# Finer interleaving of the TensorE attention loop: maximum, score and value-weighting matmuls issued in smaller pieces

A Trainium2 kernel in raw Bass, reviewed for correctness before it was run.

## The reference

~~~python
import numpy as np
import jax
import jax.numpy as jnp
def _softmax(x, axis=-1):
    return jax.nn.softmax(x, axis=axis)
def _gelu(x):
    return jax.nn.gelu(x, approximate=True)
def _silu(x):
    return jax.nn.silu(x)
def _sigmoid(x):
    return jax.nn.sigmoid(x)
def _layernorm(x, axis=-1, eps=1e-05):
    m = jnp.mean(x, axis=axis, keepdims=True)
    v = jnp.var(x, axis=axis, keepdims=True)
    return (x - m) / jnp.sqrt(v + eps)
def _scatter_add(tgt, idx, src, axis=0):
    return tgt.at[idx].add(src)
def _segment_sum(src, seg, n):
    return jax.ops.segment_sum(src, seg, n)
kernel_name = 'mk_flamingo_gated_d2_seqx_r4_0fbf85'
def setup_inputs(seed: int=0):
    np.random.seed(seed)
    _w = jnp.asarray
    def _rec_inputs():
        import jax
        import jax.numpy as jnp
        _rk = jax.random.key(seed)
        x = 7.22e-05 + 1 * jax.random.normal(jax.random.fold_in(_rk, 1), (4, 512, 256), jnp.float32)
        _lenS = 512 - jax.random.randint(jax.random.fold_in(_rk, 7), (4,), 0, max(1, 512 // 4) + 1, jnp.int32)
        _lenS2 = 512 - jax.random.randint(jax.random.fold_in(_rk, 8), (4,), 0, max(1, 512 // 4) + 1, jnp.int32)
        _ctx_1024P = jax.random.normal(jax.random.fold_in(_rk, 11), (4, 16, 256), jnp.float32)
        _ctx_1024c = jax.random.dirichlet(jax.random.fold_in(_rk, 511), 0.3 * jnp.ones((16,), jnp.float32), (4, 512))
        _ctx_1024t = jnp.einsum('bsk,bkd->bsd', _ctx_1024c, _ctx_1024P)
        _ctx_1024t = _ctx_1024t * jax.lax.rsqrt(jnp.mean(jnp.square(_ctx_1024t)) + 1e-12) * 0.953939
        ctx_1024 = 4.13588e-05 + 0.999923 * (_ctx_1024t + 0.3 * jax.random.normal(jax.random.fold_in(_rk, 611), (4, 512, 256), jnp.float32))
        _g = jax.random.normal(jax.random.fold_in(_rk, 9001), (2, 2), jnp.float32)
        _g = jnp.sign(_g) * jnp.maximum(jnp.abs(_g), 1.0) + (_g == 0) * 1.0
        g_xattn = _g[0]
        g_ffn = _g[1]
        return (x, ctx_1024, g_xattn, g_ffn)
    x, ctx_1024, g_xattn, g_ffn = _rec_inputs()
    def _L0_xattn_setup():
        import jax, jax.numpy as jnp
        import numpy as np
        import math
        D_MODEL = 256
        N_HEADS = 16
        D_K = D_MODEL // N_HEADS
        B, L = (4, 512)
        def _heads(x):
            b, l, _ = x.shape
            return x.reshape(b, l, N_HEADS, D_K).transpose(0, 2, 1, 3)
        key = jax.random.key(seed)
        ks = jax.random.split(key, 11)
        s = 1.0 / math.sqrt(D_MODEL)
        inp = {'queries': jax.random.normal(ks[0], (B, L, D_MODEL), jnp.float32), 'keys': jax.random.normal(ks[1], (B, L, D_MODEL), jnp.float32), 'values': jax.random.normal(ks[2], (B, L, D_MODEL), jnp.float32), 'Wq': jax.random.normal(ks[3], (D_MODEL, D_MODEL), jnp.float32) * s, 'bq': jax.random.normal(ks[4], (D_MODEL,), jnp.float32) * s, 'Wk': jax.random.normal(ks[5], (D_MODEL, D_MODEL), jnp.float32) * s, 'bk': jax.random.normal(ks[6], (D_MODEL,), jnp.float32) * s, 'Wv': jax.random.normal(ks[7], (D_MODEL, D_MODEL), jnp.float32) * s, 'bv': jax.random.normal(ks[8], (D_MODEL,), jnp.float32) * s, 'Wo': jax.random.normal(ks[9], (D_MODEL, D_MODEL), jnp.float32) * s, 'bo': jax.random.normal(ks[10], (D_MODEL,), jnp.float32) * s}
        return inp
    _L0_xattn_all = _L0_xattn_setup()
    _L0_xattn_in = {k: v for k, v in _L0_xattn_all.items() if k in ('Wq', 'bq', 'Wk', 'bk', 'Wv', 'bv', 'Wo', 'bo')}
    del _L0_xattn_all
    def _L0_ffn_setup():
        import jax, jax.numpy as jnp
        import numpy as np
        EPS = 1e-05
        def _quantize(W):
            gamma = jnp.mean(jnp.abs(W))
            return jnp.clip(jnp.round(W / (gamma + EPS)), -1.0, 1.0)
        key = jax.random.key(seed)
        k_x, k_w1, k_b1, k_w2, k_b2 = jax.random.split(key, 5)
        n_embd = 256
        d_ff = 4 * n_embd
        B, S = (4, 1024)
        bound1 = 1.0 / np.sqrt(n_embd)
        bound2 = 1.0 / np.sqrt(d_ff)
        x = jax.random.normal(k_x, (B, S, n_embd), dtype=jnp.float32)
        W1 = jax.random.uniform(k_w1, (d_ff, n_embd), jnp.float32, -bound1, bound1)
        b1 = jax.random.uniform(k_b1, (d_ff,), jnp.float32, -bound1, bound1)
        W2 = jax.random.uniform(k_w2, (n_embd, d_ff), jnp.float32, -bound2, bound2)
        b2 = jax.random.uniform(k_b2, (n_embd,), jnp.float32, -bound2, bound2)
        return {'x': x, 'W1': W1, 'b1': b1, 'W2': W2, 'b2': b2}
    _L0_ffn_all = _L0_ffn_setup()
    _L0_ffn_in = {k: v for k, v in _L0_ffn_all.items() if k in ('W1', 'b1', 'W2', 'b2')}
    del _L0_ffn_all
    def _L1_xattn_setup():
        import jax, jax.numpy as jnp
        import numpy as np
        BETA = 256
        NUM_HEADS = 16
        NORM = (BETA // NUM_HEADS) ** (-0.5)
        key = jax.random.key(seed)
        ks = jax.random.split(key, 6)
        B, N = (4, 512)
        D_in_q = D_in_k = D_in_v = 256
        D_out_k = D_out_v = 256
        q = jax.random.normal(ks[0], (B, N, D_in_q), dtype=jnp.float32)
        k = jax.random.normal(ks[1], (B, N, D_in_k), dtype=jnp.float32)
        v = jax.random.normal(ks[2], (B, N, D_in_v), dtype=jnp.float32)
        Wq = jax.random.normal(ks[3], (D_out_k, D_in_q), dtype=jnp.float32) * D_in_q ** (-0.5)
        Wk = jax.random.normal(ks[4], (D_out_k, D_in_k), dtype=jnp.float32) * D_in_k ** (-0.5)
        Wv = jax.random.normal(ks[5], (D_out_v, D_in_v), dtype=jnp.float32) * D_in_v ** (-0.5)
        return {'q': q, 'k': k, 'v': v, 'Wq': Wq, 'Wk': Wk, 'Wv': Wv}
    _L1_xattn_all = _L1_xattn_setup()
    _L1_xattn_in = {k: v for k, v in _L1_xattn_all.items() if k in ('Wq', 'Wk', 'Wv')}
    del _L1_xattn_all
    def _L1_ffn_setup():
        import jax, jax.numpy as jnp
        import numpy as np
        H = 256
        I = 1024
        E = 4
        LN_EPS = 1e-12
        def _layer_norm(x, gamma, beta, eps=LN_EPS):
            mu = jnp.mean(x, axis=-1, keepdims=True)
            var = jnp.mean(jnp.square(x - mu), axis=-1, keepdims=True)
            return (x - mu) * jax.lax.rsqrt(var + eps) * gamma + beta
        key = jax.random.key(seed)
        ks = jax.random.split(key, 8)
        B, S = (4, 128)
        scale = 0.02
        return {'hidden_states': jax.random.normal(ks[0], (B, S, H), jnp.float32), 'W_router': jax.random.normal(ks[1], (H, E), jnp.float32) * scale, 'W1': jax.random.normal(ks[2], (E, H, I), jnp.float32) * scale, 'b1': jax.random.normal(ks[3], (E, I), jnp.float32) * scale, 'Wo': jax.random.normal(ks[4], (I, H), jnp.float32) * scale, 'bo': jax.random.normal(ks[5], (H,), jnp.float32) * scale, 'ln_gamma': jnp.ones((H,), jnp.float32), 'ln_beta': jnp.zeros((H,), jnp.float32)}
    _L1_ffn_all = _L1_ffn_setup()
    _L1_ffn_in = {k: v for k, v in _L1_ffn_all.items() if k in ('W_router', 'W1', 'b1', 'Wo', 'bo', 'ln_gamma', 'ln_beta')}
    del _L1_ffn_all
    return {'x': x, 'ctx_1024': ctx_1024, 'g_xattn': g_xattn, 'g_ffn': g_ffn, 'L0_xattn_Wq': _L0_xattn_in['Wq'], 'L0_xattn_bq': _L0_xattn_in['bq'], 'L0_xattn_Wk': _L0_xattn_in['Wk'], 'L0_xattn_bk': _L0_xattn_in['bk'], 'L0_xattn_Wv': _L0_xattn_in['Wv'], 'L0_xattn_bv': _L0_xattn_in['bv'], 'L0_xattn_Wo': _L0_xattn_in['Wo'], 'L0_xattn_bo': _L0_xattn_in['bo'], 'L0_ffn_W1': _L0_ffn_in['W1'], 'L0_ffn_b1': _L0_ffn_in['b1'], 'L0_ffn_W2': _L0_ffn_in['W2'], 'L0_ffn_b2': _L0_ffn_in['b2'], 'L1_xattn_Wq': _L1_xattn_in['Wq'], 'L1_xattn_Wk': _L1_xattn_in['Wk'], 'L1_xattn_Wv': _L1_xattn_in['Wv'], 'L1_ffn_W_router': _L1_ffn_in['W_router'], 'L1_ffn_W1': _L1_ffn_in['W1'], 'L1_ffn_b1': _L1_ffn_in['b1'], 'L1_ffn_Wo': _L1_ffn_in['Wo'], 'L1_ffn_bo': _L1_ffn_in['bo'], 'L1_ffn_ln_gamma': _L1_ffn_in['ln_gamma'], 'L1_ffn_ln_beta': _L1_ffn_in['ln_beta']}
def reference(x, ctx_1024, g_xattn, g_ffn, L0_xattn_Wq, L0_xattn_bq, L0_xattn_Wk, L0_xattn_bk, L0_xattn_Wv, L0_xattn_bv, L0_xattn_Wo, L0_xattn_bo, L0_ffn_W1, L0_ffn_b1, L0_ffn_W2, L0_ffn_b2, L1_xattn_Wq, L1_xattn_Wk, L1_xattn_Wv, L1_ffn_W_router, L1_ffn_W1, L1_ffn_b1, L1_ffn_Wo, L1_ffn_bo, L1_ffn_ln_gamma, L1_ffn_ln_beta):
    import jax
    import jax.numpy as jnp
    def _L0_xattn_ref(queries, keys, values, Wq, bq, Wk, bk, Wv, bv, Wo, bo):
        import jax, jax.numpy as jnp
        import numpy as np
        import math
        D_MODEL = 256
        N_HEADS = 16
        D_K = D_MODEL // N_HEADS
        B, L = (4, 512)
        def _heads(x):
            b, l, _ = x.shape
            return x.reshape(b, l, N_HEADS, D_K).transpose(0, 2, 1, 3)
        Q = _heads(queries @ Wq.T + bq)
        K = _heads(keys @ Wk.T + bk)
        V = _heads(values @ Wv.T + bv)
        scores = jnp.einsum('bhqd,bhkd->bhqk', Q, K) / math.sqrt(D_K)
        t = jnp.arange(L, dtype=scores.dtype)
        time_bias = -0.1 * jnp.abs(t[None, :] - t[:, None])
        attn = jax.nn.softmax(scores + time_bias[None, None], axis=-1)
        out = jnp.einsum('bhqk,bhkd->bhqd', attn, V)
        out = out.transpose(0, 2, 1, 3).reshape(queries.shape[0], L, D_MODEL)
        return out @ Wo.T + bo
    def _L0_ffn_ref(x, W1, b1, W2, b2):
        import jax, jax.numpy as jnp
        import numpy as np
        EPS = 1e-05
        def _quantize(W):
            gamma = jnp.mean(jnp.abs(W))
            return jnp.clip(jnp.round(W / (gamma + EPS)), -1.0, 1.0)
        Wq1 = _quantize(W1)
        Wq2 = _quantize(W2)
        h = jax.nn.relu(jnp.einsum('bsd,fd->bsf', x, Wq1) + b1)
        out = jnp.einsum('bsf,df->bsd', h, Wq2) + b2
        return out
    def _L1_xattn_ref(q, k, v, Wq, Wk, Wv):
        import jax, jax.numpy as jnp
        import numpy as np
        BETA = 256
        NUM_HEADS = 16
        NORM = (BETA // NUM_HEADS) ** (-0.5)
        qp = jax.nn.relu(jnp.einsum('bnd,od->bno', q, Wq))
        kp = jax.nn.relu(jnp.einsum('bnd,od->bno', k, Wk))
        vp = jax.nn.relu(jnp.einsum('bnd,od->bno', v, Wv))
        B, N, D = qp.shape
        dh = D // NUM_HEADS
        qh = qp.reshape(B, N, NUM_HEADS, dh)
        kh = kp.reshape(B, N, NUM_HEADS, dh)
        vh = vp.reshape(B, N, NUM_HEADS, vp.shape[-1] // NUM_HEADS)
        E = NORM * jnp.einsum('bqhd,bkhd->bhqk', qh, kh)
        A = jax.nn.softmax(E, axis=-1)
        out = jnp.einsum('bhqk,bkhd->bqhd', A, vh)
        return out.reshape(B, N, -1)
    def _L1_ffn_ref(hidden_states, W_router, W1, b1, Wo, bo, ln_gamma, ln_beta):
        import jax, jax.numpy as jnp
        import numpy as np
        H = 256
        I = 1024
        E = 4
        LN_EPS = 1e-12
        def _layer_norm(x, gamma, beta, eps=LN_EPS):
            mu = jnp.mean(x, axis=-1, keepdims=True)
            var = jnp.mean(jnp.square(x - mu), axis=-1, keepdims=True)
            return (x - mu) * jax.lax.rsqrt(var + eps) * gamma + beta
        B, S, _ = hidden_states.shape
        x = hidden_states.reshape(-1, H)
        logits = x @ W_router
        expert_idx = jnp.argmax(logits, axis=-1)
        h = jnp.einsum('th,ehi->tei', x, W1) + b1
        h = jax.nn.gelu(h, approximate=False)
        onehot = jax.nn.one_hot(expert_idx, E, dtype=x.dtype)
        intermediate = jnp.einsum('te,tei->ti', onehot, h)
        y = intermediate @ Wo + bo + x
        y = _layer_norm(y, ln_gamma, ln_beta)
        return y.reshape(B, S, H)
    x = x + jnp.tanh(g_xattn[0]) * _L0_xattn_ref(_layernorm(x, axis=-1), ctx_1024, ctx_1024, L0_xattn_Wq, L0_xattn_bq, L0_xattn_Wk, L0_xattn_bk, L0_xattn_Wv, L0_xattn_bv, L0_xattn_Wo, L0_xattn_bo)
    x = x + jnp.tanh(g_ffn[0]) * _L0_ffn_ref(_layernorm(x, axis=-1), L0_ffn_W1, L0_ffn_b1, L0_ffn_W2, L0_ffn_b2)
    x = x + jnp.tanh(g_xattn[1]) * _L1_xattn_ref(_layernorm(x, axis=-1), ctx_1024, ctx_1024, L1_xattn_Wq, L1_xattn_Wk, L1_xattn_Wv)
    x = x + jnp.tanh(g_ffn[1]) * _L1_ffn_ref(_layernorm(x, axis=-1), L1_ffn_W_router, L1_ffn_W1, L1_ffn_b1, L1_ffn_Wo, L1_ffn_bo, L1_ffn_ln_gamma, L1_ffn_ln_beta)
    return x
_drawn_inputs = setup_inputs
def setup_inputs(seed=0):
    import zlib
    import numpy as np
    out = dict(_drawn_inputs(seed))
    spreads = {'g_ffn': (-1.0, 0.6), 'L1_ffn_ln_gamma': (1.0, 0.6), 'L1_ffn_ln_beta': (0.0, 2.0)}
    factors = {'L0_xattn_bq': 5.359,
     'L0_xattn_bk': 64.0,
     'L0_ffn_b1': 23.049,
     'L0_ffn_b2': 64.0,
     'L1_xattn_Wq': 8.0,
     'L1_xattn_Wk': 8.0,
     'L1_xattn_Wv': 8.0,
     'L1_ffn_W_router': 64.0,
     'L1_ffn_W1': 64.0,
     'L1_ffn_b1': 64.0,
     'L1_ffn_Wo': 64.0,
     'L1_ffn_bo': 64.0}
    for name, (base, spread) in spreads.items():
        noise = np.random.default_rng([zlib.crc32(name.encode()), seed]).standard_normal(out[name].shape)
        drawn = base * np.exp(spread * noise) if base else spread * noise
        out[name] = jnp.asarray(drawn.astype(out[name].dtype))
    for name, factor in factors.items():
        out[name] = (out[name] * factor).astype(out[name].dtype)
    return out
~~~

## The kernel before

This version passed the check below.

Parts that the change does not touch are left out, as marked.

~~~python
from contextlib import ExitStack
import numpy as np
import concourse.bass as bass
from concourse import mybir
ALU = mybir.AluOpType
ACT = mybir.ActivationFunctionType
AX = mybir.AxisListType.X
F32 = mybir.dt.float32
F32R = mybir.dt.float32r
BF16 = mybir.dt.bfloat16
F16 = mybir.dt.float16
P = 128
B, S, D = 4, 512, 256
T = B * S // P
QT = S // P
H, DH = 16, 16
C = D // P
FF = 1024
FC = FF // P
E = 4
HG = 4
G = B * H // HG
GB = H // HG
RING = 4
VW = 2 * DH
BLOCKS_Q = ((0, 0, 2), (2, 0, 1))
BLOCKS_K = ((0, 0, 1), (1, 0, 2))
LOADS = 2 * (len(BLOCKS_Q) + len(BLOCKS_K))
HALF = P // 2
KS = 3 * DH
MP = 2
NB = 12
PAIRS = HG // 2 * QT
BEHIND = 2
LOWS_DVE = (0, 1)
LOWS_POOL = (2, 3)
UNITS = 4
PROBS = 6
TIME_RATE = np.float32(0.1)
# ... lines 40 to 69 left out
HOT = 32 + E
PARTS = ("hi", "lo")
PRODUCTS = ((0, 0), (0, 1), (1, 0))
def gated_blocks_program(nc, a, out):
    with ExitStack() as ctx:
        def dram(name, shape, dt):
            return nc.dram_tensor(name, shape, dt, kind="Internal").ap()
        def sb(name, shape, dt=F32, scope=ctx):
            return scope.enter_context(nc.sbuf_tensor(name, shape, dt))
# ... lines 79 to 161 left out
        ps = [ctx.enter_context(nc.psum_tensor(f"ps_a{i}", [P, S], F32)) for i in range(2)]
        pw = [ctx.enter_context(nc.psum_tensor(f"ps_wide{i}", [P, 2 * S], F32)) for i in range(2)]
        po = ctx.enter_context(nc.psum_tensor("ps_out", [P, S], F32))
        pm = ctx.enter_context(nc.psum_tensor("ps_misc", [P, S], F32))
# ... lines 166 to 171 left out
        def sem(name):
            if name not in sems:
                sems[name] = ctx.enter_context(nc.semaphore(name))
            return sems[name]
        def wait(eng, s, v):
            if not isinstance(v, int) or v > 0:
                eng.wait_ge(s, v)
        loaded_keys, loaded_values, loaded_rows = sem("loaded_keys"), sem("loaded_values"), sem("loaded_rows")
        loaded_rest, loaded_att = sem("loaded_rest"), sem("loaded_att")
        N_KEYS, N_VALUES, N_ROWS, N_REST, N_ATT = 4, 2, 3, 7, 4
        block = ctx.enter_context(nc.Block())
        def part(v):
            return v.rearrange("(c p) n -> p c n", p=P)
        def slot(g, c=0):
            return ((g & (RING - 1)) * 2 + c) * S
        def maxima_items():
# ... lines 188 to 196 left out
        items = list(maxima_items())
        def item_slot(item):
            return pw[item_at[item] % 2]
        def vals_pair(i):
            b, q = divmod(2 * i, QT)
            return vals[:, q:q + 2, b * H:(b + 1) * H, 0:DH]
        def planes_left(eng, l, n):
            for i in range(UNITS):
                wait(eng, sem(f"planes_kept{l}_{i}"), 2 * 16 * ((n - i + UNITS - 1) // UNITS))
        @block.sync
        def _(sp):
            for signal, moves in (
# ... lines 209 to 211 left out
                (loaded_rows, ((x[:], a["x"].rearrange("(t p) d -> p t d", p=P)), (ident[:], a["ident"]),
                               (w_qkv["q"][:], part(a["L0_Wq"])))),
            ):
                for dst, src in moves:
                    sp.dma_start(dst, src).then_inc(signal, 16)
            for dst, src in (
                (w_o[:], part(a["L0_Wo"])), (gates_raw[:], a["gates"].partition_broadcast(P)),
                (bias_o[:], a["L0_bo"].partition_broadcast(P)), (bias_2[:], a["L0_b2"].partition_broadcast(P)),
                (b1_cols[:], a["L0_b1"]), (fixes[:], a["fixes"]), (order[:], a["order"]),
            ):
                sp.dma_start(dst, src).then_inc(loaded_rest, 16)
            for l in range(2):
# ... lines 224 to 231 left out
                def load_stacks(g):
                    for s_, stack, blocks in (("q", stack_q, BLOCKS_Q), ("k", stack_k, BLOCKS_K)):
                        for block_, plane, n in blocks:
                            src = planes_dram[l, s_][g, plane:plane + n].rearrange("n d (c i) t -> (n d) i c t", i=2)
                            for i in range(2):
                                rows = slice(HALF * i + block_ * DH, HALF * i + (block_ + n) * DH)
                                sp.dma_start(stack[rows, slot(g):slot(g) + 2 * S].bitcast(F32).rearrange("r (c t) -> r c t", t=S), src[:, i]
                                             ).then_inc(sem(f"stack_loaded{l}_{g % RING}"), 16)
                def send_maximum(g):
                    sp.wait_ge(sem(f"max_kept{l}"), g + 1)
                    for i in range(2):
                        sp.dma_start(stack_q[HALF * i + KS:HALF * i + KS + MP, slot(g):slot(g) + 2 * S].bitcast(F32),
                                     max_rows[i * MP * PAIRS:(i + 1) * MP * PAIRS, g % 2, :].bitcast(F32)
                                     ).then_inc(sem(f"max_sent{l}_{g % 2}"), 16)
                for b in range(B):
# ... lines 247 to 257 left out
                if l == 0:
                    sp.wait_ge(sem("vals_done0"), T // 2)
                    for s_ in "kvq":
                        sp.dma_start(w_qkv[s_][:], part(a[f"L1_W{s_}"])).then_inc(sem("w_layer1"), 16)
                if l == 1:
                    sp.wait_ge(sem("vals_done1"), T // 2)
                    sp.dma_start(w1_e_raw[:], a["L1_W1"].rearrange("e (c p) n -> p e c n", p=P)).then_inc(sem("w_moe"), 16)
                    for dst, src in ((w_mo_raw[:], part(a["L1_Wo"])), (w_router[:], part(a["L1_Wr"])),
                                     (bias_mo[:], a["L1_bo"].partition_broadcast(P)),
                                     (gamma[:], a["gamma"].partition_broadcast(P)), (beta[:], a["beta"].partition_broadcast(P))):
                        sp.dma_start(dst, src).then_inc(sem("w_moe"), 16)
                for g in range(G):
                    if g + 1 < G:
                        send_maximum(g + 1)
                    if g + RING < G:
                        sp.wait_ge(sem(f"scores_done{l}"), (g + 1) * QT * HG)
                        load_stacks(g + RING)
                if l == 0:
                    sp.wait_ge(sem("normalised0"), G)
                    sp.dma_start(w1_raw[:], part(a["L0_W1"])).then_inc(sem("w_ffn0"), 16)
                    sp.dma_start(w2_raw[:], part(a["L0_W2"])).then_inc(sem("w_ffn0"), 16)
            sp.wait_ge(sem("b1_cleared"), 1)
            for row in (0, 32):
# ... lines 281 to 290 left out
        def _(pe):
            mm, tr = nc.tensor.matmul, nc.tensor.transpose
            def project(l, s_, b, src):
                for c in range(C):
                    u = ((s_ == "q") * B + b) * C + c
                    wait(pe, sem("proj_high1" if (l, s_) == (1, "k") else f"planes_ready{l}"), u - 1)
                    for k in range(C):
                        last = mm(ps[u % 2][:], w_qkv[s_][:, k, c * P:(c + 1) * P],
                                  src[:, k, b * S:(b + 1) * S], start=(k == 0), stop=(k == C - 1))
                    last.then_inc(sem(f"proj_done{l}"), 1)
            def values(l, pairs=range(T // 2)):
                for v in pairs:
                    wait(pe, sem(f"vals_read{l}"), v - 3)
                    for i in range(2):
                        t = 2 * v + i
                        for k in range(C):
                            last = mm(vals_bank(v)[:, i * D:(i + 1) * D], ctxT[:, k, t * P:(t + 1) * P], w_qkv["v"][:, k, :],
                                      start=(k == 0), stop=(k == C - 1))
                    last.then_inc(sem(f"vals_done{l}"), 1)
            def turn_project(l, between=lambda: None):
                name = f"n{2 * l}"
                for b in range(B + 1):
                    if b < B:
                        pe.wait_ge(sem(f"normed{2 * l}"), QT * (b + 1))
                        turn(name, b, sem(f"turned_read_{name}"))
                    if b == 0:
                        between()
                    else:
                        pe.wait_ge(sem(f"turned_read_{name}"), C * b)
                        project(l, "q", b - 1, xT)
            def turn(name, b, read):
                for c in range(C):
                    u = b * C + c
                    wait(pe, read, u - 3)
                    for i in range(QT):
                        last = tr(wide(u)[:, i * P:(i + 1) * P], xn[:, b * QT + i, c * P:(c + 1) * P], ident[:])
                    last.then_inc(sem(f"turned_{name}"), 1)
            def attention(l):
                raw_done, max_done = sem(f"raw_done{l}"), sem(f"max_done{l}")
                normalised, max_kept = sem(f"normalised{l}"), sem(f"max_kept{l}")
                scores_done, exp_done = sem(f"scores_done{l}"), sem(f"exp_done{l}")
                probs_ready = sem("fixed") if l == 0 else exp_done
                rows = KS + MP + (NB if l == 0 else 0)
                def slot_free(item):
                    m = item_at[item]
                    if m < 2:
                        return
                    past = items[m - 2]
                    if past[0] == "pair":
                        pe.wait_ge(max_done, past[1] * PAIRS + past[2] + 1)
                    else:
                        if past[1] <= G:
                            pe.wait_ge(max_kept, past[1])
                        if past[1] >= BEHIND + 2:
                            pe.wait_ge(normalised, past[1] - BEHIND - 1)
                def for_maximum(g, p):
                    c, q = divmod(p, QT)
                    if p == 0:
                        pe.wait_ge(sem(f"stack_loaded{l}_{g % RING}"), 16 * LOADS * (g // RING + 1))
                    slot_free(("pair", g, p))
                    for i in range(2):
                        at = slice(HALF * i, HALF * i + KS)
                        mm(item_slot(("pair", g, p))[:, i * S:(i + 1) * S], stack_q[at, slot(g, c) + q * P:slot(g, c) + (q + 1) * P],
                           stack_k[at, slot(g, c):slot(g, c) + S], start=True, stop=True).then_inc(raw_done, 1)
                def turns(g):
                    slot_free(("turns", g))
                    bank = item_slot(("turns", g))
                    if g <= G:
                        pe.wait_ge(sem(f"max_split{l}"), g)
                        tr(bank[0:2 * MP * PAIRS, S:S + P], max_cols[:].bitcast(F32).rearrange("p i n c -> p (i n c)"), ident[:]
                           ).then_inc(sem(f"max_turned{l}"), 1)
                    o = g - BEHIND - 2
                    if o >= 0:
                        pe.wait_ge(sem(f"out_kept{l}"), o + 1)
                        for q in range(QT):
                            last = tr(bank[:, q * P:(q + 1) * P], out_rows[:, o % 2, q * P:(q + 1) * P], ident[:])
                        last.then_inc(sem(f"out_turned{l}"), 1)
                def scores(g, k, c):
                    if k == 0 and c == 0:
                        pe.wait_ge(sem(f"max_sent{l}_{g % 2}"), 32 * (g // 2 + 1))
                    for i in range(2):
                        n = (g * QT + k) * HG + 2 * c + i
                        wait(pe, exp_done, n - 2)
                        at = slice(HALF * i, HALF * i + rows)
                        mm(tiles_x[n % 3][:], stack_k[at, slot(g, c) + k * P:slot(g, c) + (k + 1) * P],
                           stack_q[at, slot(g, c):slot(g, c) + S], start=True, stop=True).then_inc(scores_done, 1)
                def weigh(n):
                    g, k = divmod(n, QT)
                    pe.wait_ge(probs_ready, n + 1 if l == 0 else HG * (n + 1))
                    if k == 0:
                        wait(pe, sem(f"out_kept{l}"), g)
                    for j in range(HG):
                        mm(po[32 * j:32 * j + VW, :], vals[:, k, g * HG + j, :], probs[n % PROBS][:, j, :],
                           start=(k == 0), stop=(k == QT - 1)).then_inc(sem(f"pv_done{l}"), 1)
                for p in range(PAIRS):
                    for_maximum(0, p)
                for p in range(PAIRS):
                    if p == PAIRS // 2:
                        turns(1)
                    for_maximum(1, p)
                pe.wait_ge(sem(f"rows_in{l}"), 16 * (N_ATT if l == 0 else 2))
                pe.wait_ge(sem(f"vals_read{l}"), T // 2)
                for g in range(G):
                    ahead = g + BEHIND
                    for k in range(QT):
                        for c in range(2):
                            scores(g, k, c)
                            if ahead < G:
                                for_maximum(ahead, 2 * k + c)
                        if k == 1:
                            turns(ahead)
                        if g * QT + k >= BEHIND:
                            weigh(g * QT + k - BEHIND)
                for n in range(G * QT - BEHIND, G * QT):
                    weigh(n)
                for g in range(G + BEHIND, G + BEHIND + 2):
                    turns(g)
            pe.wait_ge(loaded_keys, 16 * N_KEYS)
            for b in range(B):
                project(0, "k", b, ctxT)
                if b == 0:
                    pe.wait_ge(loaded_values, 16 * N_VALUES)
                values(0, (2 * b, 2 * b + 1))
            pe.wait_ge(loaded_rows, 16 * N_ROWS)
            pe.wait_ge(sem("vals_read0"), T // 2)
            turn_project(0)
            pe.wait_ge(sem("planes_ready0"), 2 * B * C)
            attention(0)
            def turn_n1(b):
                pe.wait_ge(sem("normed1"), QT * (b + 1))
                turn("n1", b, sem("rows0_lo"))
            pe.wait_ge(sem("exp_done0"), QT * B * H)
            pe.wait_ge(sem("w_layer1"), 16 * 3)
            pe.wait_ge(sem("normalised0"), G)
            turn("att", 0, sem("turned_read_att"))
            for b in range(B):
                project(1, "k", b, ctxT)
                pe.wait_ge(sem("turned_read_att"), C * (b + 1))
                if b == 2:
                    pe.wait_ge(sem("q_step"), 1)
                for t in range(b * QT, (b + 1) * QT):
                    wait(pe, sem("oproj_tmp"), t - 1)
                    for k in range(C):
                        last = mm((po, pm)[t % 2][:, 0:D], xT[:, k, t * P:(t + 1) * P], w_o[:, k, :],
                                  start=(k == 0), stop=(k == C - 1))
                    last.then_inc(sem("oproj_done"), 1)
                wait(pe, sem("vals_read1"), 2 * b)
                if b < B - 1:
                    turn("att", b + 1, sem("turned_read_att"))
                else:
                    turn_n1(0)
                values(1, (2 * b, 2 * b + 1))
                if b == 1:
                    pe.wait_ge(sem("oproj_tmp"), QT * (b + 1))
                    for w in range(2):
                        pe.wait_ge(sem("abs_sum"), w + 1)
                        mm(pm[:, D + w:D + w + 1], ones[:], quant[:, w:w + 1], start=True, stop=True
                           ).then_inc(sem("gamma_done"), 1)
            def up0(b, f):
                u = b * FC + f
                wait(pe, sem("hid0_high"), u - 1)
                for k in range(C):
                    for h, rows in enumerate((xT_hi, xT_lo)):
                        last = mm(ps[u % 2][:], w1_q[:, k, f * P:(f + 1) * P], rows[:, b % 2, k, :],
                                  start=(k == 0 and h == 0), stop=(k == C - 1 and h == 1))
                last.then_inc(sem("up0_done"), 1)
            def down0(b, q):
# ... lines 458 to 460 left out
                pe.wait_ge(sem("hid0_low"), (b + 1) * FC)
                wait(pe, sem("down0_tmp"), t - 1)
                for f in range(FC):
                    for h, rows in enumerate(PARTS):
                        last = mm((po, pm)[t % 2][:, 0:D], hid0[b % 2, rows][:, f, q * P:(q + 1) * P], w2_q[:, f, :],
                                  start=(f == 0 and h == 0), stop=(f == FC - 1 and h == 1))
                last.then_inc(sem("down0_done"), 1)
            pe.wait_ge(sem("vals_read1"), T // 2)
            pe.wait_ge(sem("w_quant"), 2)
            pe.wait_ge(sem("proj_high1"), B * C)
            for b in range(B):
                pe.wait_ge(sem("rows0_lo"), C * (b + 1))
                for f in range(FC):
                    up0(b, f)
                    if b > 0 and f % 2 == 1:
                        down0(b - 1, f // 2)
                    if f == 3 and b < B - 1:
                        turn_n1(b + 1)
            def last_block():
# ... lines 480 to 485 left out
            def prepare(b, step):
                if step == 0:
                    pe.wait_ge(sem("normed3"), QT * (b + 1))
                    wait(pe, sem("masked_done"), 2 * E * b)
                    for c in range(C):
                        for i in range(QT):
                            last = tr(wide(c)[:, i * P:(i + 1) * P], xn[:, b * QT + i, c * P:(c + 1) * P], ident[:])
                        last.then_inc(sem("turned_n3"), 1)
                elif step == 1:
                    pe.wait_ge(sem("x3_ready"), C * (b + 1))
                    for q in range(QT):
                        for k in range(C):
                            last = mm(wide(2)[:, q * E:(q + 1) * E], x3[:, k, q * P:(q + 1) * P], w_router[:, k, :],
                                      start=(k == 0), stop=(k == C - 1))
                    last.then_inc(sem("logits_done"), 1)
                elif step == 2:
# ... lines 502 to 504 left out
                    last.then_inc(sem("hot_turned"), 1)
                else:
                    pe.wait_ge(sem("x3_low"), C * (b + 1))
                    pe.wait_ge(sem("hot_read"), b + 1)
                    for e in range(E):
                        mm(wide(e), select[0:E, e, :], onehotT[0:E, b % 2, :], start=True, stop=True).then_inc(sem("hot_spread"), 1)
            pe.wait_ge(sem("w_moe"), 16 * 6)
            pe.wait_ge(sem("exp_done1"), QT * B * H)
# ... lines 513 to 517 left out
            for b in range(B):
                for f in range(FC):
                    u = b * FC + f
                    wait(pe, sem("hid1_high"), u - 1)
                    for i, (r, w) in enumerate(PRODUCTS):
                        if u == 0 and w == 1:
                            pe.wait_ge(sem("w1_low"), len(LOWS_POOL))
                            pe.wait_ge(sem("w1_low_dve"), len(LOWS_DVE))
                        for e in range(E):
                            if f == 0 and w == 0:
                                pe.wait_ge(sem("masked_done"), (2 * b + r) * E + e + 1)
                            for c in range(C):
                                mm(ps[u % 2][:], w1_parts[w][:, e, c, f * P:(f + 1) * P], masked[r][:, e, c, :],
                                          start=(i == 0 and e == 0 and c == 0), stop=False)
                    if u == 0:
                        pe.wait_ge(sem("b1_split"), 1)
                    mm(ps[u % 2][:], b1_parts[0:HOT, f * P:(f + 1) * P], onehotT[0:HOT, b % 2, :], start=False, stop=True
                       ).then_inc(sem("up1_done"), 1)
                    if b < B - 1 and f in (2, 3, 4):
                        prepare(b + 1, f - 2)
                if b < B - 1:
# ... lines 539 to 542 left out
                for q in range(QT):
                    t = b * QT + q
                    wait(pe, sem("down1_read"), t - 1)
                    for f in range(FC):
                        for i, (r, w) in enumerate(PRODUCTS):
                            last = mm((po, pm)[t % 2][:, 0:D], hid1[r][:, f, q * P:(q + 1) * P], w_mo_parts[w][:, f, :],
                                      start=(f == 0 and i == 0), stop=(f == FC - 1 and i == 2))
                    last.then_inc(sem("down1_done"), 1)
        @block.scalar
        def _(act):
            do = nc.scalar.activation
            def unit_out(l, u):
                query = u >= B * C
                act.wait_ge(sem(f"proj_done{l}"), u + 1)
                wait(act, sem(f"planes_kept{l}_{u % UNITS}"), 2 * 16 * (u // UNITS))
                if l == 0:
                    c = u % C
                    how = dict(func=ACT.Identity, bias=bias_qk[:, 0 if query else 1, c:c + 1])
                else:
                    how = dict(func=ACT.Relu)
                    if not query:
                        wait(act, sem("planes_ready1"), u - 1)
                        do(full[:, u % 2, :], ps[u % 2][:], **how)
                do(planes[:, u % UNITS, 0, :], ps[u % 2][:], **how).then_inc(sem(f"proj_high{l}"), 1)
            def keep_values(pairs):
                for i in pairs:
                    act.wait_ge(sem("vals_done1"), i + 1)
                    do(vals_pair(i), vals_bank(i).rearrange("p (n h d) -> p n h d", n=2, d=DH), ACT.Relu
                       ).then_inc(sem("vals_read1"), 1)
            def queries_out(l):
                for b in range(B + 1):
                    if b < B:
                        turned_out(f"n{2 * l}", b)
                    if b > 0:
                        for c in range(C):
                            unit_out(l, (B + b - 1) * C + c)
            def turned_out(name, b):
                for c in range(C):
                    u = b * C + c
                    act.wait_ge(sem(f"turned_{name}"), u + 1)
                    do(xT[:, c, b * S:(b + 1) * S], wide(u), ACT.Copy).then_inc(sem(f"turned_read_{name}"), 1)
            def attention(l):
                scores_done, exp_done, pv_done = sem(f"scores_done{l}"), sem(f"exp_done{l}"), sem(f"pv_done{l}")
                def keep_maximum(g):
                    n = 2 * MP * PAIRS
                    act.wait_ge(sem(f"max_turned{l}"), g + 1)
                    if g >= 2:
                        act.wait_ge(sem(f"max_sent{l}_{g % 2}"), 32 * (g // 2))
                    do(max_rows[0:n, g % 2, :], item_slot(("turns", g + 1))[0:n, S:S + P], ACT.Copy
                       ).then_inc(sem(f"max_kept{l}"), 1)
                def keep_out(g):
                    act.wait_ge(pv_done, QT * HG * (g + 1))
                    wait(act, sem(f"out_turned{l}"), g - 1)
                    do(out_rows[:, g % 2, :], po[:], ACT.Copy).then_inc(sem(f"out_kept{l}"), 1)
                def weights(g, k, j):
                    n = g * QT + k
                    act.wait_ge(scores_done, n * HG + j + 1)
                    if j == 0 and n >= PROBS:
                        act.wait_ge(pv_done, HG * (n - PROBS + 1))
                    do(probs[n % PROBS][:, j, :], tiles_x[(n * HG + j) % 3][:], ACT.Exp, scale=0.25).then_inc(exp_done, 1)
                keep_maximum(0)
                planes_left(act, l, 2 * B * C)
                for g in range(G):
                    for k in range(QT):
                        for j in range(HG):
                            weights(g, k, j)
                            if k == 2 and j == 0 and g + 1 < G:
                                keep_maximum(g + 1)
                            if k == 2 and j == 1 and g > 0:
                                keep_out(g - 1)
                keep_out(G - 1)
            act.wait_ge(loaded_keys, 16 * N_KEYS)
            for b in range(B):
                for c in range(C):
                    unit_out(0, b * C + c)
            queries_out(0)
            act.wait_ge(loaded_rest, 16 * N_REST)
            do(gates[:], gates_raw[:], ACT.Tanh).then_inc(sem("gates"), 1)
            attention(0)
            act.wait_ge(sem("normalised0"), G)
            def rows0_high(b):
                act.wait_ge(sem("oproj_done"), T)
                wait(act, sem("up0_done"), (b - 1) * FC)
                for c in range(C):
                    act.wait_ge(sem("turned_n1"), b * C + c + 1)
                    do(xT_hi[:, b % 2, c, :], wide(b * C + c), ACT.Copy).then_inc(sem("rows0_hi"), 1)
            turned_out("att", 0)
            for b in range(B):
                for c in range(C):
                    unit_out(1, b * C + c)
                if b < 2:
                    act.wait_ge(sem("w_ffn0"), 32)
                    wait(act, sem("abs_sum"), b)
                    do(w_abs[:], (w1_raw, w2_raw)[b][:].rearrange("p c n -> p (c n)"), ACT.Abs,
                       accum_out=quant[:, b:b + 1]).then_inc(sem("abs_sum"), 1)
                if b < B - 1:
                    turned_out("att", b + 1)
                else:
                    rows0_high(0)
                keep_values((2 * b, 2 * b + 1))
            planes_left(act, 1, B * C)
            for b in range(B):
                wait(act, sem("down0_done"), QT * (b - 1))
                for f in range(FC):
                    u = b * FC + f
                    act.wait_ge(sem("up0_done"), u + 1)
                    wait(act, sem("hid0_low"), u - 3)
                    do(hid0_full[:, u % 4, :], ps[u % 2][:], ACT.Relu, bias=b1_cols[:, f:f + 1])
                    do(hid0[b % 2, "hi"][:, f, :], ps[u % 2][:], ACT.Relu, bias=b1_cols[:, f:f + 1]).then_inc(sem("hid0_high"), 1)
                    if f == 3 and b < B - 1:
                        rows0_high(b + 1)
            act.wait_ge(sem("down0_done"), QT * (B - 1))
# ... lines 655 to 675 left out
            for b in range(B):
                wait(act, sem("down1_done"), QT * b)
                for f in range(FC):
                    u = b * FC + f
                    act.wait_ge(sem("up1_done"), u + 1)
                    wait(act, sem("hid1_low"), u - 1)
                    do(hid1_full[:, u % 2, :], ps[u % 2][:], ACT.Gelu)
                    do(hid1[0][:, f, :], ps[u % 2][:], ACT.Gelu).then_inc(sem("hid1_high"), 1)
                    if b < B - 1 and f == 2:
                        rows1(b + 1)
        @block.gpsimd
        def _(pool):
# ... lines 688 to 690 left out
            def roots(n, b, q=None):
                pool.wait_ge(sem("var_ready"), n * B + b + (q or 0) + 1)
                ts = slice(b * QT, (b + 1) * QT) if q is None else slice(b * QT + q, b * QT + q + 1)
                v.tensor_tensor(root[:, ts], var_eps[:, ts], minus_half[:, ts], ALU.pow).then_inc(sem("root_ready"), 1)
            def keys_low(b):
# ... lines 696 to 700 left out
            def attention(l):
                def split_maximum(g):
                    max_neg_ready, max_high = sem(f"max_neg{l}"), sem(f"max_high{l}")
                    pool.wait_ge(sem(f"max_done{l}"), PAIRS * (g + 1))
                    wait(pool, sem(f"max_split{l}"), g)
                    v.tensor_scalar(max_neg[:], row_max[:, g % 2], -1.0, None, ALU.mult).then_inc(max_neg_ready, 1)
                    pool.wait_ge(max_neg_ready, g + 1)
                    wait(pool, sem(f"max_turned{l}"), g)
                    v.tensor_copy(max_cols[:, :, 0, :], max_neg[:]).then_inc(max_high, 1)
                    pool.wait_ge(max_high, g + 1)
                    v.tensor_tensor(max_cols[:, :, 1, :], max_neg[:], max_cols[:, :, 0, :], ALU.subtract
                                    ).then_inc(sem(f"max_split{l}"), 1)
                def fix(n):
                    k = n % QT
                    pool.wait_ge(sem("exp_done0"), HG * (n + 1))
                    block_ = probs[n % PROBS][:, :, k * P:(k + 1) * P]
                    v.tensor_tensor(block_, block_, fixes[:, k % 2, :].unsqueeze(1).broadcast_to([P, HG, P]), ALU.mult
                                    ).then_inc(sem("fixed"), 1)
                for g in range(BEHIND):
                    split_maximum(g)
                for g in range(G):
                    if l == 0:
                        for k in range(QT):
                            fix(g * QT + k)
                    if g + BEHIND < G:
                        split_maximum(g + BEHIND)
                if l == 1:
                    for b in range(B - 1):
                        roots(3, b)
            for i in range(2):
                pool.dma_start(stack_q[HALF * i + KS + MP:HALF * i + KS + MP + NB, :].rearrange("r (n t) -> r n t", t=S),
                               a["rows_q"].unsqueeze(1).broadcast_to([NB, RING * 2, S])).then_inc(sem("rows_in0"), 16)
                pool.dma_start(stack_k[HALF * i + KS:HALF * i + KS + MP + NB, :].rearrange("r (n t) -> r n t", t=S),
                               a["rows_k"].unsqueeze(1).broadcast_to([MP + NB, RING * 2, S])).then_inc(sem("rows_in0"), 16)
            for b in range(B):
# ... lines 736 to 775 left out
        def _(dve):
# ... lines 777 to 823 left out
            def attention(l):
                max_done = sem(f"max_done{l}")
                def maximum(g, p):
                    dve.wait_ge(sem(f"raw_done{l}"), 2 * (g * PAIRS + p + 1))
                    if p == 0:
                        wait(dve, sem(f"max_neg{l}"), g - 1)
                    v.tensor_reduce(row_max[:, g % 2, :, p], item_slot(("pair", g, p))[:].rearrange("p (i k) -> p i k", i=2),
                                    AX, ALU.max).then_inc(max_done, 1)
                def normalise(g):
                    b, n = divmod(g, GB)
                    dve.wait_ge(sem(f"out_turned{l}"), g + 1)
                    wait(dve, sem(f"normalised{l}"), g)
                    o = item_slot(("turns", g + BEHIND + 2))[:, 0:S].rearrange("p (q j w) -> p q j w", q=QT, w=32)
                    v.reciprocal(recip[:], o[:, :, :, DH]).then_inc(sem(f"recip{l}"), 1)
# ... lines 838 to 863 left out
            def add_gated(step, t, bias, gate):
                dve.wait_ge(sem(f"{step}_done"), t + 1)
                v.tensor_tensor(tmp[:, t % 2, :], (po, pm)[t % 2][:, 0:D], bias, ALU.add).then_inc(sem(f"{step}_tmp"), 1)
                dve.wait_ge(sem(f"{step}_tmp"), t + 1)
                v.scalar_tensor_tensor(out=x[:, t, :], in0=tmp[:, t % 2, :], scalar=gates[:, gate:gate + 1],
                                       in1=x[:, t, :], op0=ALU.mult, op1=ALU.add).then_inc(sem(f"{step}_added"), 1)
            v.memset(ones[:], 1.0).then_inc(sem("dve_const"), 1)
            v.memset(vals[:, :, :, DH:VW], 1.0).then_inc(sem("dve_const"), 1)
            v.memset(onehot[:], 0.0).then_inc(sem("dve_const"), 1)
            dve.wait_ge(loaded_keys, 16 * N_KEYS)
# ... lines 874 to 890 left out
            def rows0_low(b):
                wait(dve, sem("up0_done"), (b - 1) * FC)
                for c in range(C):
                    u = b * C + c
# ... lines 895 to 932 left out
            def route(b):
# ... lines 934 to 938 left out
                dve.wait_ge(rt, k + 1)
                wait(dve, sem("hot_turned"), b)
                v.tensor_tensor(onehot[:, :, 0:E], logits[:], top[:].unsqueeze(2).broadcast_to([P, QT, E]), ALU.is_equal
                                ).then_inc(rt, 1)
# ... lines 943 to 958 left out
            def mask(b, h, e):
                if e == 0 and h == 0:
                    wait(dve, sem("up1_done"), FC * b)
                if h == 0:
                    dve.wait_ge(sem("hot_spread"), b * E + e + 1)
# ... lines 964 to 967 left out
            def residual(t):
                dve.wait_ge(sem("down1_done"), t + 1)
                v.tensor_tensor(xn[:, t, :], (po, pm)[t % 2][:, 0:D], xn[:, t, :], ALU.add).then_inc(sem("down1_read"), 1)
                dve.wait_ge(sem("down1_read"), t + 1)
                v.tensor_tensor(xn[:, t, :], xn[:, t, :], bias_mo[:], ALU.add).then_inc(sem("biased_out"), 1)
            def finish(b, q=None):
# ... lines 974 to 977 left out
                for i, (by, op) in enumerate(((gamma, ALU.mult), (beta, ALU.add))):
                    v.tensor_tensor(rows, rows, by[:].unsqueeze(1).broadcast_to([P, len(ts), D]), op).then_inc(sem("scaled"), 1)
                    dve.wait_ge(sem("scaled"), 2 * (b + (q or 0)) + i + 1)
                xb = x[:, ts[0]:ts[-1] + 1, :]
# ... lines 982 to 1030 left out
def kernel(**inputs):
    import concourse.bacc as _bacc
    from concourse.bass_utils import run_bass_kernel_spmd as _run
    def host(name):
        return np.asarray(inputs[name])
    def cols(v):
        return v.reshape(-1, P).T
    def grouped(v):
# ... lines 1039 to 1059 left out
    for name, v in lay.items():
        v = np.ascontiguousarray(v)
        arrays[f"in_{name}"] = v
        args[name] = nc.dram_tensor(f"in_{name}", v.shape, mybir.dt.from_np(v.dtype), kind="ExternalInput").ap()
    out = nc.dram_tensor("out_x", (B * S, D), F32, kind="ExternalOutput").ap()
# ... lines 1065 to 1068 left out
~~~

## The change

The change breaks the TensorE work of the attention loop into smaller steps, so that short matmuls of different kinds alternate. While `ahead < G`, each score matmul is followed by one maximum matmul on the opposite 64-row half of the array. The weighting of the values is issued in two column halves of 256 queries, one after each pair of score matmuls. The counts on `pv_done` are doubled on the ScalarE side to match the doubled number of matmuls.

~~~diff
--- before.py
+++ after.py
@@ -342,17 +342,17 @@
                         if past[1] <= G:
                             pe.wait_ge(max_kept, past[1])
                         if past[1] >= BEHIND + 2:
                             pe.wait_ge(normalised, past[1] - BEHIND - 1)
-                def for_maximum(g, p):
+                def for_maximum(g, p, i, first):
                     c, q = divmod(p, QT)
-                    if p == 0:
+                    if p == 0 and first:
                         pe.wait_ge(sem(f"stack_loaded{l}_{g % RING}"), 16 * LOADS * (g // RING + 1))
-                    slot_free(("pair", g, p))
-                    for i in range(2):
-                        at = slice(HALF * i, HALF * i + KS)
-                        mm(item_slot(("pair", g, p))[:, i * S:(i + 1) * S], stack_q[at, slot(g, c) + q * P:slot(g, c) + (q + 1) * P],
-                           stack_k[at, slot(g, c):slot(g, c) + S], start=True, stop=True).then_inc(raw_done, 1)
+                    if first:
+                        slot_free(("pair", g, p))
+                    at = slice(HALF * i, HALF * i + KS)
+                    mm(item_slot(("pair", g, p))[:, i * S:(i + 1) * S], stack_q[at, slot(g, c) + q * P:slot(g, c) + (q + 1) * P],
+                       stack_k[at, slot(g, c):slot(g, c) + S], start=True, stop=True).then_inc(raw_done, 1)
                 def turns(g):
                     slot_free(("turns", g))
                     bank = item_slot(("turns", g))
                     if g <= G:
@@ -364,46 +364,52 @@
                         pe.wait_ge(sem(f"out_kept{l}"), o + 1)
                         for q in range(QT):
                             last = tr(bank[:, q * P:(q + 1) * P], out_rows[:, o % 2, q * P:(q + 1) * P], ident[:])
                         last.then_inc(sem(f"out_turned{l}"), 1)
-                def scores(g, k, c):
-                    if k == 0 and c == 0:
+                def scores(g, k, c, i):
+                    if k == 0 and c == 0 and i == 0:
                         pe.wait_ge(sem(f"max_sent{l}_{g % 2}"), 32 * (g // 2 + 1))
+                    n = (g * QT + k) * HG + 2 * c + i
+                    wait(pe, exp_done, n - 2)
+                    at = slice(HALF * i, HALF * i + rows)
+                    mm(tiles_x[n % 3][:], stack_k[at, slot(g, c) + k * P:slot(g, c) + (k + 1) * P],
+                       stack_q[at, slot(g, c):slot(g, c) + S], start=True, stop=True).then_inc(scores_done, 1)
+                def weigh(n, part):
+                    if n < 0:
+                        return
+                    g, k = divmod(n, QT)
+                    if part == 0:
+                        pe.wait_ge(probs_ready, n + 1 if l == 0 else HG * (n + 1))
+                    if part == 0 and k == 0:
+                        wait(pe, sem(f"out_kept{l}"), g)
+                    cols = slice(part * S // 2, (part + 1) * S // 2)
+                    for j in range(HG):
+                        mm(po[32 * j:32 * j + VW, cols], vals[:, k, g * HG + j, :], probs[n % PROBS][:, j, cols],
+                           start=(k == 0), stop=(k == QT - 1), skip_group_check=True).then_inc(sem(f"pv_done{l}"), 1)
+                for p in range(PAIRS):
                     for i in range(2):
-                        n = (g * QT + k) * HG + 2 * c + i
-                        wait(pe, exp_done, n - 2)
-                        at = slice(HALF * i, HALF * i + rows)
-                        mm(tiles_x[n % 3][:], stack_k[at, slot(g, c) + k * P:slot(g, c) + (k + 1) * P],
-                           stack_q[at, slot(g, c):slot(g, c) + S], start=True, stop=True).then_inc(scores_done, 1)
-                def weigh(n):
-                    g, k = divmod(n, QT)
-                    pe.wait_ge(probs_ready, n + 1 if l == 0 else HG * (n + 1))
-                    if k == 0:
-                        wait(pe, sem(f"out_kept{l}"), g)
-                    for j in range(HG):
-                        mm(po[32 * j:32 * j + VW, :], vals[:, k, g * HG + j, :], probs[n % PROBS][:, j, :],
-                           start=(k == 0), stop=(k == QT - 1)).then_inc(sem(f"pv_done{l}"), 1)
-                for p in range(PAIRS):
-                    for_maximum(0, p)
+                        for_maximum(0, p, i, i == 0)
                 for p in range(PAIRS):
                     if p == PAIRS // 2:
                         turns(1)
-                    for_maximum(1, p)
+                    for i in range(2):
+                        for_maximum(1, p, i, i == 0)
                 pe.wait_ge(sem(f"rows_in{l}"), 16 * (N_ATT if l == 0 else 2))
                 pe.wait_ge(sem(f"vals_read{l}"), T // 2)
                 for g in range(G):
                     ahead = g + BEHIND
                     for k in range(QT):
                         for c in range(2):
-                            scores(g, k, c)
-                            if ahead < G:
-                                for_maximum(ahead, 2 * k + c)
-                        if k == 1:
-                            turns(ahead)
-                        if g * QT + k >= BEHIND:
-                            weigh(g * QT + k - BEHIND)
+                            for i in range(2):
+                                scores(g, k, c, i)
+                                if ahead < G:
+                                    for_maximum(ahead, 2 * k + c, 1 - i, i == 0)
+                            if k == 1 and c == 1:
+                                turns(ahead)
+                            weigh(g * QT + k - BEHIND, c)
                 for n in range(G * QT - BEHIND, G * QT):
-                    weigh(n)
+                    for part in range(2):
+                        weigh(n, part)
                 for g in range(G + BEHIND, G + BEHIND + 2):
                     turns(g)
             pe.wait_ge(loaded_keys, 16 * N_KEYS)
             for b in range(B):
@@ -590,16 +596,16 @@
                         act.wait_ge(sem(f"max_sent{l}_{g % 2}"), 32 * (g // 2))
                     do(max_rows[0:n, g % 2, :], item_slot(("turns", g + 1))[0:n, S:S + P], ACT.Copy
                        ).then_inc(sem(f"max_kept{l}"), 1)
                 def keep_out(g):
-                    act.wait_ge(pv_done, QT * HG * (g + 1))
+                    act.wait_ge(pv_done, 2 * QT * HG * (g + 1))
                     wait(act, sem(f"out_turned{l}"), g - 1)
                     do(out_rows[:, g % 2, :], po[:], ACT.Copy).then_inc(sem(f"out_kept{l}"), 1)
                 def weights(g, k, j):
                     n = g * QT + k
                     act.wait_ge(scores_done, n * HG + j + 1)
                     if j == 0 and n >= PROBS:
-                        act.wait_ge(pv_done, HG * (n - PROBS + 1))
+                        act.wait_ge(pv_done, 2 * HG * (n - PROBS + 1))
                     do(probs[n % PROBS][:, j, :], tiles_x[(n * HG + j) % 3][:], ACT.Exp, scale=0.25).then_inc(exp_done, 1)
                 keep_maximum(0)
                 planes_left(act, l, 2 * B * C)
                 for g in range(G):
~~~

## The check

The check is the build for the chip, then a run in the instruction-level simulator with its race detector on. The run must end, and the outputs must be finite and agree with the reference within bounds. The ways it can end:

A. it passes
B. a data race: two accesses to the same memory (SBUF, PSUM or DRAM) that nothing orders, a PSUM bank conflict among them
C. a semaphore race: a wait that different increments can meet, or an increment or clear that is not ordered with a wait and can change what the wait sees
D. deadlock or hang: instructions wait on each other for ever, whether the build finds the cycle, the simulator stops, or the run times out
E. NaN or inf turns up in an output or on the way
F. wrong values: finite, but they differ from the reference by more than the check allows
G. a read of memory that was never written or still holds another tile's data, or an access out of bounds
H. the build refuses the kernel: no space, an operand or instruction that the hardware rules do not allow, or a check of the builder such as low-precision accumulation
I. the chip stops the program with an error

## The review, before the run

**Accumulation in `po` (least trusted).** `po` is `[P, S]` in F32: 512 columns, 2 KiB per partition, exactly one PSUM bank. Head `j` owns partitions `32*j:32*j + VW` with `VW = 32`, one quadrant. The old code had one accumulation group per quadrant, over `k = 0..3`. The new code opens two groups in the same bank and quadrant, columns 0–255 (`part` 0) and 256–511 (`part` 1). Both use `start=(k == 0)`.

The issue order comes from `weigh(g * QT + k - BEHIND, c)`: (k0,p0), (k0,p1), (k1,p0), (k1,p1), and so on. The PSUM page of the Trainium skill says that a starting matmul clears the written bits over the whole 2 KiB bank in the quadrants it writes, not only over its own columns. For each `j`:

- (k0,p0) starts: the bits are cleared, columns 0–255 are written and their bits are set.
- (k0,p1) starts: the bits of all 512 columns are cleared, and only columns 256–511 are set again.
- (k1,p0) has `start=False`, but the bits of columns 0–255 are clear. It overwrites, and the k=0 sum is lost.
- (k1,p1) adds correctly. Steps k=2 and k=3 add correctly in both halves.

Queries 0–255 of every head and batch therefore lose keys 0–127, in both layers. The ones in `vals[:, :, :, DH:VW]` lose the same block, so the denominator shrinks too, and the result is a clean softmax over keys 128–511. In layer 0 the time bias puts most of the weight of queries 0–127 on the lost keys, so the error is of order one. `skip_group_check=True` silences the check that would object to two open groups; it does not change the bits. A correct form would start only at `k == 0 and part == 0`.

**Could it become NaN?** Layer 1 has sharp scores, since `Wq` and `Wk` are scaled by 8. A query whose best key is in the lost block keeps only `exp(-gap)` terms. In fp32 or bf16 range the gap must pass about 88 before the reciprocal overflows. Typical gaps are some tens, so this is possible only in the tail. The dtype of `probs` is not shown; fp16 would make it likely.

**`pv_done` counts.** There are 8 increments per `n` and 32 per group. `keep_out` waits for `2 * QT * HG * (g + 1)` = 32(g+1). `weights` waits for `2 * HG * (n - PROBS + 1)`, which is both halves of `n-6`. Both are right.

**Reuse of `po`.** The `out_kept` wait stands at `part == 0 and k == 0`; part 1 follows in order on the same engine. Safe.

**Earlier `weigh` at k=2, c=0.** It needs `keep_out(g-1)`, which ScalarE runs after `weights(g, 2, 1)`. That needs only scores j=0 and j=1, both already issued. `keep_maximum(g+1)` needs `turns(g+2)`, issued at k=1. There is no cycle.

**`turns` position.** It still falls after pair 3 and before pair 4 of `ahead`, matching the prologue, so the alternation of the `pw` slots holds.

**`for_maximum`.** In the main loop the half is `1 - i` and `first` is `i == 0`, so the stack and slot waits precede the first matmul of the pair. `raw_done` still gains 2 per pair, as VectorE's `2 * (g * PAIRS + p + 1)` expects. The reversed half order is harmless because both halves finish before the count is met.

**`scores`.** Numbering `n`, `exp_done` waiting for `n - 2` over three tiles, and `scores_done` are all unchanged.

**`probs`.** The `probs_ready` wait at part 0 covers all 512 columns, so part 1 needs no wait of its own.

**Shapes.** Output `[32, 256]`, stationary `[128, 32]` and moving `[128, 256]` agree. `n < 0` returns early, and the tail loop covers the last two blocks with both parts. The first write of every column is an overwrite, so no uninitialised read arises.

Chances: A 6%, B 2%, C 1%, D 2%, E 15%, F 71%, G 1%, H 2%, I 0%.

Forecast: F

## The result

The version produced NaN or inf.

~~~text
NonfiniteError: recip has 96 nonfinite elements, 0.29296875%
~~~

## The repair

A later version passed the same check. Against the failing version:

~~~diff
--- before.py
+++ after.py
@@ -378,19 +378,19 @@
                         return
                     g, k = divmod(n, QT)
                     if part == 0:
                         pe.wait_ge(probs_ready, n + 1 if l == 0 else HG * (n + 1))
                     if part == 0 and k == 0:
                         wait(pe, sem(f"out_kept{l}"), g)
                     cols = slice(part * S // 2, (part + 1) * S // 2)
                     for j in range(HG):
                         mm(po[32 * j:32 * j + VW, cols], vals[:, k, g * HG + j, :], probs[n % PROBS][:, j, cols],
-                           start=(k == 0), stop=(k == QT - 1), skip_group_check=True).then_inc(sem(f"pv_done{l}"), 1)
+                           start=(k == 0 and part == 0), stop=(k == QT - 1), skip_group_check=True).then_inc(sem(f"pv_done{l}"), 1)
                 for p in range(PAIRS):
                     for i in range(2):
                         for_maximum(0, p, i, i == 0)
                 for p in range(PAIRS):
                     if p == PAIRS // 2:
                         turns(1)
                     for i in range(2):
                         for_maximum(1, p, i, i == 0)
                 pe.wait_ge(sem(f"rows_in{l}"), 16 * (N_ATT if l == 0 else 2))
~~~

## Why

**The fault.** Two accumulation groups are opened in the same PSUM bank and quadrants. The lines are in `weigh`:

`mm(po[32 * j:32 * j + VW, cols], vals[:, k, g * HG + j, :], probs[n % PROBS][:, j, cols],`
`start=(k == 0), stop=(k == QT - 1), skip_group_check=True)`

`po` is `[P, S]` in F32, which is 512 columns of 4 bytes, one 2 KiB bank per partition. Head `j` owns one 32-partition quadrant, and the two values of `part` share it by columns. The PSUM page of the Trainium skill says that a starting matmul clears the written bits of the whole bank in the quadrants it writes, and leaves the data alone.

For any group `g`, the events in one quadrant are these:

- k=0, part 0 starts: it writes columns 0–255 and sets their bits.
- k=0, part 1 starts: it clears the bits of all 512 columns, then writes and sets 256–511.
- k=1, part 0 does not start, but finds the bits of columns 0–255 clear. It overwrites the k=0 sum.
- All later matmuls add.

Queries 0–255 therefore lose keys 0–127. The denominator, read by `v.reciprocal(recip[:], o[:, :, :, DH])`, comes from the ones columns of `vals` through the same matmuls, so it loses them too.

**From wrong sums to a nonfinite value.** The row maximum is still taken over all 512 keys. In layer 1, where no time bias is added, that keeps the denominator near 1 or above when every key is counted. When a query's best key is in the lost block, only terms of the form exp(−gap) remain.

Layer 1 is sharp. Pre-activation queries and keys have a standard deviation near 8, and the scale is 0.25, so for one query the scores vary over keys with a standard deviation near 26. A gap near 88 is a little over three of these. One layer holds 4 × 16 × 256 = 16384 affected query and head pairs, so some such gaps are plausible, though the gap that counts, from the best lost key to the best kept one, was not measured. A sum that underflows to zero, or to a value small enough, has an infinite reciprocal.

That the message names `recip`, and no tensor upstream of it, fits a finite denominator at or near zero.

**What is not settled.** 96 elements at 0.29296875% means a total of 32768. One `reciprocal` call writes 128 × 4 × 4 = 2048 elements, and 16 calls (`G`) make 32768, one layer's worth. The message does not say over what it counts. The layer that produced the infinities is not shown either, nor is the dtype of `probs`. Layer 0 could contribute if `probs` is narrow: its maximum omits the time bias, and query 0 loses every key nearer than 128 steps, leaving a bias of −12.8 or below.

**The repair.** The only changed expression is `start=(k == 0 and part == 0)`. Now k=0, part 0 clears the whole bank once. Part 1 at k=0 finds its own bits clear, so it overwrites without clearing anything. From k=1 on, both halves find their bits set and add.

This cures the sums; it does not hide them. The skill page lists this idiom for groups on disjoint columns. `skip_group_check=True` is in the passing version as well, so it is not the fault; in the failing version, judging by its name, it left the two starting groups unchallenged.

The new order of `for_maximum`, `scores` and `turns`, and the doubled `pv_done` counts, stand unchanged in the version that passed.

## On a chip

Yes. The Trainium skill's PSUM page reports, from measurement on trn2, that a second starting matmul in the same bank and quadrant makes the first group's next matmul overwrite its partial sum, with no error raised. Wrong attention sums on a chip rest on that page; infinities there are likely for the same inputs but not run.

## The review in hindsight

The review found the cause, the lost keys and the exact correction, but chose F where the result was E. The step that decided the diagnosis was the bit-by-bit walk through (k0,p0), (k0,p1), (k1,p0) with `po` measured as one bank.

The step that was left unfinished is: "Typical gaps are some tens, so this is possible only in the tail." The size of the tail was never set against the number of trials. One infinite element anywhere is enough, and each layer has 16384 affected query and head pairs.

The reference shows the scale: `'L1_xattn_Wq': 8.0` and `'L1_xattn_Wk': 8.0` give a score spread near 26 over keys, so a gap near 88 is little more than three standard deviations. The review's `exp(-gap)` already takes it that the subtracted maximum still covers the lost keys, which is what removes the floor under the denominator, but it did not spell this out. `v.reciprocal(recip[:], ...)` is reached before any output is compared, so an infinity there ends the run before wrong values can be compared.

## What to carry to other kernels

When a matmul's output is split by columns inside one PSUM bank, recheck every `start` flag: on trn2 a start clears the written bits of the whole bank in its quadrants. No matmul may start there while another column group in the same bank and quadrants is unfinished; in the passing form only the first matmul issued starts, and the other group's first matmul finds its bits still clear from that start and overwrites by itself. A disabled group check deserves this walk by hand. When a softmax sum loses terms while its maximum does not, compare the score spread with the exponent's range over all rows: a single row that underflows turns a wrong value into an infinity.
